# A change to a kernel

A Trainium2 kernel in raw Bass. Each change is traced through the code before it is run; then its result is given, and at the end why.

## The inputs

From the reference program:

~~~python
kernel_name = 'mk_audio_tower_d1_tok_audfeat768_r4_4d8de6'
~~~

The reference program's inputs, by name, type and shape:

~~~text
x: float32 [64, 125, 192]
L0_tok_w: float32 [192, 192]
L0_attn_w_qkv: float32 [192, 576]
L0_attn_b_qkv: float32 [576]
L0_attn_w_l: float32 [12, 12]
L0_attn_b_l: float32 [12]
L0_attn_w_w: float32 [12, 12]
L0_attn_b_w: float32 [12]
L0_attn_w_proj: float32 [192, 192]
L0_attn_b_proj: float32 [192]
L0_ffn_gate_weight: float32 [16, 192]
L0_ffn_Wg: float32 [16, 768, 192]
L0_ffn_Wu: float32 [16, 768, 192]
L0_ffn_Wd: float32 [16, 192, 768]
L0_ffn_Ws_g: float32 [384, 192]
L0_ffn_Ws_u: float32 [384, 192]
L0_ffn_Ws_d: float32 [192, 384]
~~~

## The kernel

This version passes the check below. Parts that the changes do not touch are left out, as marked.

~~~python
from contextlib import ExitStack, contextmanager
import concourse.bass as bass
from concourse import mybir
ALU = mybir.AluOpType
ACT = mybir.ActivationFunctionType
AX = mybir.AxisListType
F32 = mybir.dt.float32
F32R = mybir.dt.float32r
BF16 = mybir.dt.bfloat16
I32 = mybir.dt.int32
U32 = mybir.dt.uint32
BATCH, FRAMES, C = 64, 125, 192
POOL = 2
WIN = (FRAMES - POOL) // POOL + 1
HEADS = 12
HD = C // HEADS
# ... lines 17 to 19 left out
TOKENS = BATCH * WIN
# ... lines 21 to 23 left out
KC = 2
HC = C // KC
SEQS = 2
TT = SEQS * WIN
TILES = TOKENS // TT
HALF = HEADS // 2
PAIRS = HEADS // 2
SECOND = 64
SP_ = SECOND + WIN
# ... lines 33 to 40 left out
VR = 2 * WIN + 1
# ... lines 42 to 46 left out
SLOTS = CAP // GROUP
HI = CAP // 16
LO = 16
# ... lines 50 to 56 left out
def count_ge(eng, sem, value):
    if isinstance(value, int) and value <= 0:
        return
    eng.wait_ge(sem, value)
def live(i, off):
    return not isinstance(i, int) or 0 <= i + off < TILES
def upto(t, off):
    if isinstance(t, int):
        return min(t + off + 1, TILES)
    return t + (off + 1)
# ... lines 67 to 78 left out
def audio_tower(nc, xT, xp, w_tok, w_qkv, b_qkv, w_l, b_l, w_w, b_w, w_proj, b_proj,
# ... lines 80 to 84 left out
    with ExitStack() as ctx:
        ctx.enter_context(nc.allow_non_contiguous_dma(reason="layout of small tables"))
        def sb(name, shape, dt=F32, scope=ctx):
            return scope.enter_context(nc.sbuf_tensor(name, shape, dt))
        def sem(name):
# ... lines 90 to 96 stand in the diff
        hn2T = sb("hn2T", [HC, KC, TOKENS], F32, ffn_in)
        ffn_in.close()
# ... lines 99 to 110 left out
        before = sb("before", [128, 128])
# ... lines 112 to 116 left out
        att = ExitStack()
        w_tok_sb = sb("w_tok_sb", [HC, KC, C], scope=att)
        w_qkv_sb = sb("w_qkv_sb", [HC + 1, KC, 3 * C], scope=att)
        w_proj_sb = sb("w_proj_sb", [HC + 1, KC, C], scope=att)
        mix_in = sb("mix_in", [HC, KC, HEADS], scope=att)
        mix_out = sb("mix_out", [VR, PAIRS, HEADS], scope=att)
        bl_row = sb("bl_row", [HC + 1, HEADS], scope=att)
        minus_half = sb("minus_half", [TT, 1], scope=att)
# ... lines 125 to 132 stand in the diff
        rstd2 = [sb(f"rstd2_{p}", [TT, 1], scope=att) for p in range(2)]
# ... lines 134 to 142 stand in the diff
        prob = [sb(f"prob{p}", [SP_, HEADS, WIN], scope=att) for p in range(2)]
        probT_both = sb("probT", [VR, 2, PAIRS, SP_], scope=att)
        probT = [probT_both[:, p] for p in range(2)]
        o_sb = [sb(f"o_sb{p}", [SP_, C], scope=att) for p in range(2)]
        oT = [sb(f"oT{p}", [HC + 1, KC, TT], scope=att) for p in range(2)]
        row = [sb(f"row{p}", [TT, ROW], scope=att) for p in range(2)]
# ... lines 149 to 181 left out
        hot.close()
        w_hi = [sb(f"w_hi{p}", [128, 2, 2, F_EXP], F32R) for p in range(2)]
# ... lines 184 to 191 stand in the diff
        ps_hT = bank[6][0:HC, 0:KC * TT].rearrange("p (k n) -> p k n", k=KC)
        ps_pool = bank[6][0:TT, 256:256 + C]
        ps_o = bank[7][0:SP_, 0:C]
        ps_oT = bank[7][0:HC, 0:KC * SP_].rearrange("p (k n) -> p k n", k=KC)
        ps_r = bank[7][0:TT, 256:256 + C]
        ps_g, ps_u, ps_y, ps_x = bank[0:2], bank[2:4], bank[4:6], bank[6:8]
# ... lines 198 to 200 left out
        mix_out_loaded = sem("mix_out_loaded")
        proj_loaded = sem("proj_loaded")
        ffn_loaded = sem("ffn_loaded")
        const_pool = sem("const_pool")
# ... lines 205 to 210 stand in the diff
        var1_ready = sem("var1_ready")
        rstd1_ready = sem("rstd1_ready")
        hn_ready = sem("hn_ready")
        hnT_mm = sem("hnT_mm")
        hnT_ready = sem("hnT_ready")
        qk_mm = sem("qk_mm")
        v_mm = sem("v_mm")
        q_ready = sem("q_ready")
        k_ready = sem("k_ready")
        v_ready = sem("v_ready")
        ks0_ready = sem("ks0_ready")
        ks1_ready = sem("ks1_ready")
        vs0_ready = sem("vs0_ready")
        vs1_ready = sem("vs1_ready")
        s_mm = sem("s_mm")
        max_ready = sem("max_ready")
        recip_ready = sem("recip_ready")
        o_ready = sem("o_ready")
        oT_mm = sem("oT_mm")
        hsum_ready = sem("hsum_ready")
        exp_done = sem("exp_done")
        prob_ready = sem("prob_ready")
        pt_mm = sem("pt_mm")
        probT_ready = sem("probT_ready")
        o_mm = sem("o_mm")
        oT_ready = sem("oT_ready")
# ... lines 237 to 242 left out
        hn2T_ready = sem("hn2T_ready")
        gate_mm = sem("gate_mm")
        gate_tanh = sem("gate_tanh")
        score_ready = sem("score_ready")
        sct_mm = sem("sct_mm")
        row_ready = sem("row_ready")
# ... lines 249 to 298 left out
                     (("sp", nc.sync), ("pool", nc.gpsimd), ("pe", nc.tensor), ("dve", nc.vector))}
        def attention_over(eng):
            for s in (hn2T_ready, row_ready, gate_tanh, score_ready, prob_ready, hn2_ready, oT_ready,
                      o_ready, oT_mm, o_mm, r_mm, sct_mm, gate_mm, pt_mm, v_mm, vs0_ready, vs1_ready, ks0_ready,
                      ks1_ready, probT_ready, rstd2_ready, exp_done, hn2T_mm):
# ... lines 304 to 314 stand in the diff
                return 32 * ((t + off - p) // 2 + 1)
            return 16 * t + 16 * (off - p + 2)
        def apart(eng):
            eng.sem_inc(own_waits[eng.engine], 1)
        block = ctx.enter_context(nc.Block())
        @block.sync
        def _(sp):
# ... lines 322 to 328 stand in the diff
            halves = "(k p) n -> p k n"
            load_x(0, 0)
            sp.dma_start(w_tok_sb[:], w_tok.rearrange(halves, k=KC)).then_inc(tok_loaded, 16)
            load_x(1, 1)
            sp.dma_start(w_qkv_sb[0:HC], w_qkv.rearrange(halves, k=KC)).then_inc(qkv_loaded, 16)
            sp.dma_start(w_qkv_sb[HC:HC + 1, 0, :], b_qkv).then_inc(qkv_loaded, 16)
            for half in range(2):
                sp.dma_start(mix_out[half * WIN:(half + 1) * WIN],
                             w_w.rearrange("(j a) g -> a j g", a=2)[half:half + 1].to_broadcast([WIN, PAIRS, HEADS])
                             ).then_inc(mix_out_loaded, 16)
            sp.dma_start(mix_out[VR - 1:VR], b_w.unsqueeze(1).to_broadcast([1, PAIRS, HEADS])
                         ).then_inc(mix_out_loaded, 16)
            sp.dma_start(w_proj_sb[0:HC], w_proj.rearrange(halves, k=KC)).then_inc(proj_loaded, 16)
            sp.dma_start(w_proj_sb[HC:HC + 1, 0, :], b_proj).then_inc(proj_loaded, 16)
            def load_ffn():
                sp.dma_start(w_gate_sb[:], w_gate.rearrange(halves, k=KC)).then_inc(ffn_loaded, 16)
                sp.dma_start(wsg_sb[:], wsg.rearrange(halves, k=KC)).then_inc(ffn_loaded, 16)
                sp.dma_start(wsu_sb[:], wsu.rearrange(halves, k=KC)).then_inc(ffn_loaded, 16)
# ... lines 347 to 358 left out
            def step(i, par):
                if live(i, -3):
                    t, p = i - 3, (par + 1) % 2
                    sp.wait_ge(row_ready, upto(t, 0))
                    apart(sp)
                    sp.dma_start(rows_dram[bass.ds(t * TT, TT), :], row[p][:]).then_inc(row_stored[p], 16)
                    sp.dma_start(score_dram[:, bass.ds(t * TT, TT)], scoreT[p][:]).then_inc(row_stored[p], 16)
# ... lines 366 to 405 left out
        def _(pool):
            def routing_tables(n):
# ... lines 408 to 423 left out
                else:
                    pool.iota(iota_t[:], [[1, TILES], [0, EXPERTS]], base=0, channel_multiplier=0,
                              allow_small_or_imprecise_dtypes=True).then_inc(const_pool, 1)
            pool.memset(ident[:], 0.0).then_inc(const_pool, 1)
            pool.memset(minus_half[:], -0.5).then_inc(const_pool, 1)
            pool.memset(probT_both[:], 1.0).then_inc(const_pool, 1)
# ... lines 430 to 455 stand in the diff
                    t, p = i + 2, par
                    pool.wait_ge(var1_ready, upto(t, 0))
                    count_ge(pool, hn_ready, upto(t, -2))
                    pool.tensor_tensor(rstd1[p][:], stats1[:, 8:9], minus_half[:], ALU.pow).then_inc(rstd1_ready, 1)
                if isinstance(i, int) and i >= LOOP_TO:
                    each = -(-TABLE_STEPS // (TILES - LOOP_TO))
# ... lines 462 to 466 left out
            for l in range(LO - LO_DVE):
                pool.wait_ge(hot_lo_ready, l + 1)
                pool.tensor_tensor(hot_id[:, 0, l, :], hot_id[:, 0, l, :], iota_t[:].rearrange("p t e -> p (t e)"),
                                   ALU.mult).then_inc(hot_tile_ready, 1)
# ... lines 471 to 484 left out
            def scatter(e, p):
# ... lines 486 to 492 left out
                for j in range(GROUP):
                    pool.indirect_dma_start(out=out_rows, out_offset=bass.IndirectOffsetOnAxis(
                        ap=idx_s[p][:, j:j + 1].bitcast(U32), axis=0),
                        in_=yo[p][:, j, :], in_offset=None, compute_op=ALU.add).then_inc(scattered, 16)
# ... lines 497 to 512 left out
        def _(act):
            for k in range(KC):
                act.dma_start(mix_in[:, k, :], w_l[k * HALF:(k + 1) * HALF, :].unsqueeze(1)
                              .to_broadcast([HALF, HD, HEADS])).then_inc(mix_in_loaded, 16)
            act.dma_start(bl_row[HC:HC + 1, :], b_l).then_inc(mix_in_loaded, 16)
            act.wait_ge(const_pool, CONSTS)
            act.wait_ge(const_dve, 8)
            def exponentials(t, p, b):
# ... lines 521 to 528 stand in the diff
                    t, p = i + 1, (par + 1) % 2
                    act.wait_ge(hnT_mm, upto(t, 0))
                    count_ge(act, v_mm, upto(t, -2))
                    for k in range(KC):
                        ins = nc.scalar.copy(
                            hnT[p][0:HC, k, :, 0:2 * WIN].rearrange("p s (a m) -> p s a m", a=2),
                            ps_hT[:, k, :].rearrange("p (s m) -> p s m", s=SEQS)
                            .unsqueeze(2).to_broadcast([HC, SEQS, 2, WIN]))
# ... lines 537 to 544 stand in the diff
                if live(i, -2):
                    t = i - 2
                    act.wait_ge(hn2T_mm, upto(t, 0))
                    nc.scalar.copy(hn2T[:, :, bass.ds(t * TT, TT)], ps_hT).then_inc(hn2T_ready, 1)
# ... lines 549 to 557 stand in the diff
                    t, p = i - 3, (par + 1) % 2
                    act.wait_ge(sct_mm, upto(t, 0))
                    nc.scalar.copy(row[p][:, C:ROW], ps_sct).then_inc(row_ready, 1)
                if live(i, 1):
# ... lines 562 to 574 stand in the diff
                    count_ge(act, oT_mm, upto(t, -2))
                    nc.scalar.copy(o_sb[p][:], ps_o).then_inc(o_ready, 1)
                if live(i, -2):
# ... lines 578 to 582 left out
                    nc.scalar.activation(scoreT[p][:], ps_gate, ACT.Tanh, scale=0.5).then_inc(gate_tanh, 1)
                if live(i, -1):
# ... lines 585 to 587 left out
                    for s in range(SEQS):
                        ins = nc.scalar.copy(oT[p][0:HC, :, s * WIN:(s + 1) * WIN],
                                             ps_oT[:, :, s * SECOND:s * SECOND + WIN])
                    ins.then_inc(oT_ready, 1)
                if live(i, 0):
# ... lines 593 to 602 stand in the diff
                    nc.scalar.activation(scoreT[p][:], scoreT[p][:], ACT.Copy, bias=0.5, scale=0.5
                                         ).then_inc(score_ready, 1)
# ... lines 605 to 616 left out
            def split_high(e, p, m):
                act.wait_ge(in_loaded, 48 * e + 48)
                count_ge(act, u_mm, FC_EXP * (e - 1))
                nc.scalar.copy(w_hi[p][:, m], raw_in[:, m]).then_inc(w_hi_ready, 1)
# ... lines 621 to 625 left out
            def split_down(e, p):
                act.wait_ge(down_loaded, 16 * e + 16)
                count_ge(act, y_mm, GROUP * (e - 1))
                nc.scalar.copy(w_down[p][:, :, 0, :], raw_down[:]).then_inc(down_hi_ready, 1)
            def x_high(e, p):
                act.wait_ge(xgT_mm, e + 1)
                count_ge(act, u_mm, FC_EXP * (e - 1))
                nc.scalar.copy(x_hi[p][:], ps_x[0][0:MAIN, 0:CAP]).then_inc(x_hi_ready, 1)
                nc.scalar.copy(x_rem[p][0:REM], ps_x[1][0:REM, 0:CAP]).then_inc(x_hi_ready, 1)
# ... lines 635 to 638 left out
            def act_high(e, p, f):
# ... lines 640 to 642 left out
                nc.scalar.copy(act_hi[p][:, f, :], act_full[f % 2]).then_inc(act_hi_ready, 1)
# ... lines 644 to 671 left out
                expert(e + 1, 1)
            expert(EXPERTS - 2, 0)
# ... lines 674 to 686 stand in the diff
                dve.bn_aggr(stats[:, 6:8], stats[:, 0:6]).then_inc(seq, 1)
                dve.wait_ge(seq, n + 1)
                dve.tensor_scalar(stats[:, 8:9], stats[:, 7:8], LN_EPS, None, ALU.add).then_inc(var_ready, 1)
            def normalised(dst, src, stats, rstd):
                return dve.tensor_scalar(dst, src, stats[:, 6:7], rstd[:, 0:1], ALU.subtract, ALU.mult)
            def scaled_keys(t, p):
                if isinstance(t, int) and t < 2:
# ... lines 694 to 702 stand in the diff
                dve.memset(hnT[p][HC:HC + 1, 0, :, 0:2 * WIN], 1.0).then_inc(const_dve, 1)
                dve.memset(hnT[p][HC:HC + 1, 0, :, 2 * WIN:VR], float(WIN)).then_inc(const_dve, 1)
                dve.memset(qT[p][HC:HC + 1, 0], 1.0).then_inc(const_dve, 1)
                dve.memset(oT[p][HC:HC + 1, 0], 1.0).then_inc(const_dve, 1)
            def greatest(p, b):
                dve.tensor_reduce(minus_max[p][:, HALF * b:HALF * (b + 1)],
                                  ps_s[b][0:SP_, 0:HALF * WIN].rearrange("p (g m) -> p g m", m=WIN),
                                  AX.X, ALU.max, negate=True).then_inc(max_ready, 1)
            def step(i, par):
                tr, m = i - 2, 3 * upto(i - 2, -1)
                h_out = h_all[:, bass.ds(tr, 1), :].rearrange("p a c -> p (a c)") if live(i, -2) else None
                if live(i, -2):
                    dve.wait_ge(r_mm, upto(tr, 0))
                    dve.tensor_tensor(h_out, h_out, ps_r, ALU.add).then_inc(res_seq, 1)
                    dve.wait_ge(res_seq, m + 1)
                    apart(dve)
                    dve.bn_stats(stats2[:, 0:6], h_out).then_inc(res_seq, 1)
                if live(i, 0):
                    t, p = i, par
                    dve.wait_ge(s_mm, 2 * upto(t, -1) + 1)
                    count_ge(dve, exp_done, upto(t, -2))
# ... lines 724 to 731 stand in the diff
                if live(i, -2):
                    count_ge(dve, hn2T_mm, upto(tr, -2))
                    if not (isinstance(tr, int) and tr < 2):
                        dve.wait_ge(row_stored[par], stored_of(tr, par, -2))
# ... lines 736 to 778 stand in the diff
            pipeline(dve, step)
            attention_over(dve)
# ... lines 781 to 785 left out
            def try_bits(s):
# ... lines 787 to 789 left out
                for k, unused in enumerate((above, equal, picked)):
                    dve.tensor_scalar(unused[:], score[:], cand[:, k:k + 1].bitcast(F32), 0.0, ALU.is_ge, ALU.add,
                                      accum_out=count[:, k:k + 1]).then_inc(counted, 1)
# ... lines 793 to 802 left out
            def shared_act(n, b, p, f):
                dve.wait_ge(sh_silu, n + 1)
                dve.wait_ge(sh_u_mm, n + 1)
                dve.tensor_tensor(act_sh[p][:, f, :], silu[b][:], ps_u[b][:, 0:GT], ALU.mult).then_inc(sh_act, 1)
            def shared_out(g, p, half):
                dve.wait_ge(sh_y_mm, 2 * g + half + 1)
                dve.tensor_tensor(base[p][:, 2 * half:2 * half + 2, :],
                                  h_all[:, bass.ds(GROUP * g + 2 * half, 2), :],
                                  ps_y[half][0:TT, 0:2 * C].rearrange("p (j c) -> p j c", c=C),
                                  ALU.add).then_inc(sh_base, 1)
# ... lines 813 to 842 left out
            dve.tensor_scalar(above[:], score[:], thr_f, 0.0, ALU.is_gt, ALU.add,
                              accum_out=totals[:, 0:1]).then_inc(route_seq, 1)
            dve.tensor_scalar(equal[:], score[:], thr_f, 0.0, ALU.is_equal, ALU.add,
                              accum_out=totals[:, 1:2]).then_inc(totals_ready, 1)
            dve.wait_ge(totals_ready, 1)
            dve.tensor_tensor_scan(scan[:], equal[:], zeros[:], 0.0, ALU.add, ALU.add).then_inc(route_seq, 1)
            def route(k):
                if k == 1:
# ... lines 851 to 854 left out
                    dve.tensor_tensor(room[:, 1:2], room[:, 0:1], ps_x[0][:, 3:4],
                                      ALU.subtract).then_inc(route_seq, 1)
                    dve.wait_ge(route_seq, 4)
                    dve.scalar_tensor_tensor(out=equal[:], in0=scan[:], scalar=room[:, 1:2], in1=equal[:],
                                             op0=ALU.is_le, op1=ALU.mult).then_inc(route_seq, 1)
                    dve.wait_ge(route_seq, 5)
                    dve.tensor_tensor(picked[:], above[:], equal[:], ALU.add).then_inc(route_seq, 1)
# ... lines 862 to 866 left out
                if k == 4:
                    dve.wait_ge(sel_mm, 1)
                    dve.scalar_tensor_tensor(out=above[:], in0=scan[:], scalar=ps_x[0][:, 4:5], in1=picked[:],
                                             op0=ALU.add, op1=ALU.mult).then_inc(pos_ready, 1)
# ... lines 871 to 884 left out
            def one_hot(k):
# ... lines 886 to 890 left out
                for h in range(4 * k, min(4 * k + 4, HI)):
                    ins = dve.tensor_scalar(hot_hi[:, h, :], pos_hi[:], float(h), None, ALU.is_equal)
# ... lines 893 to 940 left out
            def expert_out(e, p, j):
# ... lines 942 to 947 left out
                dve.tensor_scalar(scaled[:], y[:, 0:C], top[p][:, j:j + 1], None, ALU.mult).then_inc(scaled_ready, 1)
                dve.wait_ge(scaled_ready, GROUP * e + (j + 1))
                dve.scalar_tensor_tensor(out=yo[p][:, j, :], in0=y[:, C:2 * C], scalar=top[p][:, j:j + 1],
                                         in1=scaled[:], op0=ALU.mult, op1=ALU.add).then_inc(yo_ready, 1)
            def expert_act(e, f):
# ... lines 953 to 955 left out
                dve.tensor_tensor(act_full[f % 2], silu[f % 2][:], ps_u[f % 2][:, 0:CAP],
                                  ALU.mult).then_inc(act_ready, 1)
            def act_low(e, p, f):
# ... lines 959 to 961 left out
                dve.tensor_tensor(act_lo[p][:, f, :], act_full[f % 2], act_hi[p][:, f, :].bitcast(F32),
                                  ALU.subtract).then_inc(act_lo_ready, 1)
# ... lines 964 to 1006 left out
        def _(pe):
# ... lines 1008 to 1010 left out
            def product(out, pairs, sync=None):
                for n, (lhsT, rhs) in enumerate(pairs):
                    ins = nc.tensor.matmul(out, lhsT, rhs, start=(n == 0), stop=(n == len(pairs) - 1))
                return ins
            def mixed_scores(p, b):
                g0 = HALF * b
                for s in range(SEQS):
# ... lines 1018 to 1020 left out
                    ins = product(ps_s[b][at, 0:HALF * WIN].rearrange("p (g m) -> p g m", m=WIN), [
                        (qT[p][0:HC + 1, 0, rows], ks[p][0:HC + 1, 0, g0:g0 + HALF, keys]),
                        (qT[p][0:HC, 1, rows], ks[p][0:HC, 1, g0:g0 + HALF, keys])])
                ins.then_inc(s_mm, 1)
            def step(i, par):
                if live(i, 0):
                    t, p = i, par
# ... lines 1028 to 1034 stand in the diff
                    t, p = i + 1, (par + 1) % 2
                    pe.wait_ge(hn_ready, upto(t, 0))
                    pe.wait_ge(pool_tanh, upto(t, 0))
                    for k in range(KC):
                        ins = nc.tensor.transpose(ps_hT[:, k, :], hn[p][:, k * HC:(k + 1) * HC], ident[0:TT, 0:TT])
                    ins.then_inc(hnT_mm, 1)
                if live(i, 0):
                    mixed_scores(par, 1)
                if live(i, 1):
                    t, p = i + 1, (par + 1) % 2
                    pe.wait_ge(hnT_ready, upto(t, 0))
                    if isinstance(t, int) and t == 0:
# ... lines 1047 to 1052 stand in the diff
                            (w_qkv_sb[0:HC + 1, 0, cols], hnT[p][0:HC + 1, 0, :, 0:WIN]),
                            (w_qkv_sb[0:HC, 1, cols], hnT[p][0:HC, 1, :, 0:WIN])])
                    ins.then_inc(qk_mm, 1)
                if live(i, -2):
# ... lines 1057 to 1060 left out
                    for k in range(KC):
                        ins = nc.tensor.transpose(ps_hT[:, k, :], row[p][:, k * HC:(k + 1) * HC], ident[0:TT, 0:TT])
                    ins.then_inc(hn2T_mm, 1)
                if live(i, -3):
                    t, p = i - 3, (par + 1) % 2
                    pe.wait_ge(score_ready, upto(t, 0))
                    count_ge(pe, row_ready, upto(t, -1))
                    count_ge(pe, res_seq, 3 * upto(t, 1))
                    apart(pe)
                    nc.tensor.transpose(ps_sct, scoreT[p][:], ident[0:EXPERTS, 0:EXPERTS]).then_inc(sct_mm, 1)
                if live(i, 1):
# ... lines 1072 to 1077 stand in the diff
                        ins = product(ps_v[:, s, :], [(lhs[0], w_qkv_sb[0:HC + 1, 0, cols]),
                                                      (lhs[1], w_qkv_sb[0:HC, 1, cols])])
                    ins.then_inc(v_mm, 1)
# ... lines 1081 to 1087 stand in the diff
                if live(i, -1):
                    t, p = i - 1, (par + 1) % 2
                    pe.wait_ge(probT_ready, upto(t, 0))
                    pe.wait_ge(vs0_ready, upto(t, 0))
                    pe.wait_ge(vs1_ready, upto(t, 0))
# ... lines 1093 to 1095 left out
                    for j in range(PAIRS):
                        for s in range(SEQS):
                            n = VR if j == 0 else 2 * WIN
                            at = slice(s * SECOND, s * SECOND + (SECOND, WIN)[s])
                            ins = nc.tensor.matmul(ps_o[at, :], probT[p][0:n, j, at], vs[p][0:n, s, j, :],
                                                   start=(j == 0), stop=(j == PAIRS - 1))
                    ins.then_inc(o_mm, 1)
                if live(i, -2):
                    t = i - 2
                    pe.wait_ge(hn2T_ready, upto(t, 0))
                    if isinstance(t, int) and t == 0:
# ... lines 1107 to 1113 stand in the diff
                    t, p = i - 1, (par + 1) % 2
                    pe.wait_ge(o_ready, upto(t, 0))
                    for k in range(KC):
                        ins = nc.tensor.transpose(ps_oT[:, k, :], o_sb[p][:, k * HC:(k + 1) * HC],
                                                  ident[0:SP_, 0:SP_])
                    ins.then_inc(oT_mm, 1)
                if live(i, 0):
                    t, p = i, par
                    pe.wait_ge(prob_ready, upto(t, 0))
                    count_ge(pe, probT_ready, upto(t, -1))
                    for j in range(PAIRS):
                        ins = nc.tensor.transpose(ps_pt[j // 3][0:2 * WIN, (j % 3) * SP_:(j % 3 + 1) * SP_],
                                                  prob[p][:, 2 * j:2 * j + 2, :].rearrange("p h m -> p (h m)"),
                                                  ident[0:SP_, 0:SP_])
                    ins.then_inc(pt_mm, 1)
                if live(i, -1):
                    t, p = i - 1, (par + 1) % 2
                    pe.wait_ge(oT_ready, upto(t, 0))
                    if isinstance(t, int) and t == 0:
                        pe.wait_ge(proj_loaded, 32)
                    count_ge(pe, res_seq, 3 * upto(t, -1))
# ... lines 1135 to 1143 stand in the diff
                count_ge(pe, sh_act, n - 1)
                product(banks[b][:, 0:GT], [(w[:, k, cols], hn2T[:, k, bass.ds(g * GT, GT)])
                                            for k in range(KC)]).then_inc(done, 1)
            def shared_down(g, p, half):
                pe.wait_ge(sh_act, FC_SH * g + FC_SH)
                count_ge(pe, sh_base, 2 * g + half - 1)
                for j in range(2 * half, 2 * half + 2):
                    ins = product(ps_y[half][0:TT, (j % 2) * C:(j % 2 + 1) * C],
                                  [(act_sh[p][:, f, j * TT:(j + 1) * TT], wsd_sb[:, f, :]) for f in range(FC_SH)])
                ins.then_inc(sh_y_mm, 1)
# ... lines 1154 to 1184 left out
            def route(k):
# ... lines 1186 to 1195 left out
                if k == 4:
                    pe.wait_ge(pos_ready, 1)
                    for j in range(GROUP):
                        ins = nc.tensor.transpose(ps_x[1][0:TT, j * 128:(j + 1) * 128],
                                                  above[:, j * TT:(j + 1) * TT], ident[:])
                    ins.then_inc(posT_mm, 1)
# ... lines 1202 to 1207 left out
            for e in range(EXPERTS):
                for t in range(TILES):
                    te = t * EXPERTS + e
                    ins = nc.tensor.matmul(ps_x[0][0:HI, e * 2 * LO:(e + 1) * 2 * LO], hot_hi[:, :, te],
                                           hot_id[:, :, :, te].rearrange("p a l -> p (a l)"),
                                           start=(t == 0), stop=(t == TILES - 1))
            ins.then_inc(ids_mm, 1)
# ... lines 1215 to 1217 left out
            def turn_in(e, p):
                pe.wait_ge(gathered[p], 32 * e - 32 * p + 64)
                count_ge(pe, x_lo_ready, 2 * e)
                for k, cols in ((0, slice(0, MAIN)), (1, slice(MAIN, C))):
                    for j in range(GROUP):
                        ins = nc.tensor.transpose(ps_x[k][0:cols.stop - cols.start, j * SLOTS:(j + 1) * SLOTS],
                                                  xg[p][:, j, cols], ident[0:SLOTS, 0:SLOTS])
                ins.then_inc(xgT_mm, 1)
# ... lines 1226 to 1235 left out
            def expert_down(e, p):
                pe.wait_ge(act_lo_ready, FC_EXP * e + FC_EXP)
                pe.wait_ge(down_lo_ready, DOWN_PIECES * (e + 1))
                for j in range(GROUP):
                    count_ge(pe, yo_ready, GROUP * e + (j - 1))
                    slots = slice(j * SLOTS, (j + 1) * SLOTS)
                    for f in range(FC_EXP):
                        nc.tensor.matmul(ps_y[j % 2][0:SLOTS, 0:2 * C], act_hi[p][:, f, slots],
                                         w_down[p][:, f].rearrange("p a c -> p (a c)"), start=(f == 0), stop=False)
                        ins = nc.tensor.matmul(ps_y[j % 2][0:SLOTS, C:2 * C], act_lo[p][:, f, slots],
# ... lines 1246 to 1309 left out
~~~

## The check

Each version is built for the chip and then run in the instruction-level simulator with its race detector on. The run must end, and the outputs must be finite and agree with the reference within bounds. A version can fail by a data race, a semaphore race, a deadlock, NaN or inf, wrong values, a read of memory that it has not written, or a refusal by the build. The simulator fills memory that was never written with NaN and refuses most reads of bytes that still belong to an earlier tile.

## Change 1, to the kernel above

~~~diff
--- before.py
+++ after.py
@@ -90,7 +90,9 @@
             return ctx.enter_context(nc.semaphore(name))
         def sems(name, n=2):
             return [sem(f"{name}{i}") for i in range(n)]
-        bank = [ctx.enter_context(nc.psum_tensor(f"bank{i}", [128, 512], F32)) for i in range(8)]
+        pair = [ctx.enter_context(nc.psum_tensor(f"bank{2 * i}_{2 * i + 1}", [128, 2, 512], F32)) for i in range(2)]
+        bank = [pair[i // 2][:, i % 2] for i in range(4)]
+        bank += [ctx.enter_context(nc.psum_tensor(f"bank{i}", [128, 512], F32)) for i in range(4, 8)]
         ident = sb("ident", [128, 128])
         ffn_in = ExitStack()
         h_all = sb("h_all", [TT, TILES, C], F32, ffn_in)
@@ -125,8 +127,7 @@
         xT_in = [sb(f"xT_in{p}", [HC, KC, POOL, TT], scope=att) for p in range(2)]
         xp_in = [sb(f"xp_in{p}", [TT, POOL, C], scope=att) for p in range(2)]
         dT = [sb(f"dT{p}", [HC, KC, TT], scope=att) for p in range(2)]
-        tanh_d = [sb(f"tanh_d{p}", [TT, C], scope=att) for p in range(2)]
-        diff = sb("diff", [TT, C], scope=att)
+        diff = [sb(f"diff{p}", [TT, C], scope=att) for p in range(2)]
         stats1 = sb("stats1", [TT, 12], scope=att)
         stats2 = sb("stats2", [TT, 12], scope=att)
         rstd1 = [sb(f"rstd1_{p}", [TT, 1], scope=att) for p in range(2)]
@@ -134,9 +135,9 @@
         hn = [sb(f"hn{p}", [TT, C], scope=att) for p in range(2)]
         hnT = [sb(f"hnT{p}", [HC + 1, KC, SEQS, VR], scope=att) for p in range(2)]
         qT = [sb(f"qT{p}", [HC + 1, KC, TT], scope=att) for p in range(2)]
-        kT = [sb(f"kT{p}", [HC, KC, TT], scope=att) for p in range(2)]
+        kT = [sb(f"kT{p}", [HC, TT], scope=att) for p in range(2)]
         ks = [sb(f"ks{p}", [HC + 1, KC, HEADS, TT], scope=att) for p in range(2)]
-        v_sb = [sb(f"v_sb{p}", [VR, SEQS, C], scope=att) for p in range(2)]
+        v_sb = [sb(f"v_sb{p}", [VR, C], scope=att) for p in range(2)]
         vs = [sb(f"vs{p}", [VR, SEQS, PAIRS, C], scope=att) for p in range(2)]
         minus_max = [sb(f"minus_max{p}", [SP_, HEADS], scope=att) for p in range(2)]
         ssum = [sb(f"ssum{p}", [SP_, HEADS], scope=att) for p in range(2)]
@@ -184,8 +185,10 @@
         w_lo = [sb(f"w_lo{p}", [128, 2, 2, F_EXP], F32R) for p in range(2)]
         w_down = [sb(f"w_down{p}", [128, FC_EXP, 2, C], F32R) for p in range(2)]
         ps_s = [bank[0], bank[1]]
+        ps_s_both = pair[0][0:SP_, :, 0:HALF * WIN].rearrange("p b (g m) -> p b g m", m=WIN)
         ps_gate = bank[0][0:EXPERTS, 372:372 + TT]
         ps_pt = [bank[2], bank[3]]
+        ps_pt_both = pair[1][0:2 * WIN, :, 0:3 * SP_].rearrange("p b (a n) -> p b a n", a=3)
         ps_qk = bank[4][0:HC, 0:4 * TT].rearrange("p (a n) -> p a n", a=4)
         ps_v = bank[5][0:VR, 0:SEQS * C].rearrange("p (s c) -> p s c", s=SEQS)
         ps_sct = bank[7][0:TT, 448:448 + EXPERTS]
@@ -205,6 +208,7 @@
         const_dve = sem("const_dve")
         x_loaded = sems("x_loaded")
         dT_ready = sem("dT_ready")
+        diff_ready = sem("diff_ready")
         pool_mm = sem("pool_mm")
         pool_tanh = sem("pool_tanh")
         pool_seq = sem("pool_seq")
@@ -304,11 +308,11 @@
                 eng.wait_ge(s, TILES)
             for s in row_stored:
                 eng.wait_ge(s, 32 * (TILES // 2))
-        def scale_values(eng, p, s):
+        def scale_values(eng, p, s, values):
             shape = [VR, PAIRS, HEADS, HD]
             return eng.tensor_tensor(
                 vs[p][:, s, 0:PAIRS, :].rearrange("p j (g d) -> p j g d", d=HD),
-                v_sb[p][:, s, :].rearrange("p (g d) -> p g d", d=HD).unsqueeze(1).to_broadcast(shape),
+                values.rearrange("p (g d) -> p g d", d=HD).unsqueeze(1).to_broadcast(shape),
                 mix_out[:].unsqueeze(3).to_broadcast(shape), ALU.mult)
         def stored_of(t, p, off):
             if isinstance(t, int):
@@ -322,7 +326,9 @@
             def load_x(t, p):
                 count_ge(sp, dT_ready, upto(t, -2))
                 apart(sp)
-                count_ge(sp, pool_seq, 5 * upto(t, -2))
+                count_ge(sp, diff_ready, upto(t, -2))
+                apart(sp)
+                count_ge(sp, pool_seq, 4 * upto(t, -2))
                 apart(sp)
                 sp.dma_start(xT_in[p][:], xT[t]).then_inc(x_loaded[p], 16)
                 sp.dma_start(xp_in[p][:], xp[t]).then_inc(x_loaded[p], 16)
@@ -430,26 +436,40 @@
             pool.wait_ge(const_pool, 3)
             pool.affine_select(out=ident[:], in_=ident[:], compare_op=ALU.not_equal, fill=1.0,
                                base=0, pattern=[[-1, 128]], channel_multiplier=1).then_inc(const_pool, 1)
+            def loaded_of(t, p):
+                return 32 * ((t - p) // 2 + 1) if isinstance(t, int) else 16 * t + 16 * (2 - p)
             def step(i, par):
                 if live(i, -2):
                     t, p = i - 2, par
                     pool.wait_ge(var2_ready, upto(t, 0))
                     count_ge(pool, hn2_ready, upto(t, -2))
                     pool.tensor_tensor(rstd2[p][:], stats2[:, 8:9], minus_half[:], ALU.pow).then_inc(rstd2_ready, 1)
+                if live(i, 3):
+                    t, p = i + 3, (par + 1) % 2
+                    pool.wait_ge(x_loaded[p], loaded_of(t, p))
+                    apart(pool)
+                    count_ge(pool, pool_mm, upto(t, -2))
+                    apart(pool)
+                    pool.tensor_tensor(dT[p][:], xT_in[p][:, :, 0, :], xT_in[p][:, :, 1, :],
+                                       ALU.subtract).then_inc(dT_ready, 1)
+                    count_ge(pool, pool_seq, 4 * upto(t, -2))
+                    apart(pool)
+                    pool.tensor_tensor(diff[p][:], xp_in[p][:, 0, :], xp_in[p][:, 1, :],
+                                       ALU.subtract).then_inc(diff_ready, 1)
                 if live(i, 0):
                     t, p = i, par
                     if isinstance(t, int) and t == 0:
                         pool.wait_ge(mix_out_loaded, 16 * 3)
                     pool.wait_ge(v_ready, upto(t, 0))
                     count_ge(pool, o_mm, upto(t, -2))
-                    scale_values(pool, p, 0).then_inc(vs0_ready, 1)
+                    scale_values(pool, p, 0, v_sb[p][:]).then_inc(vs0_ready, 1)
                 if live(i, 1):
                     t, p = i + 1, (par + 1) % 2
                     if isinstance(t, int) and t == 0:
                         pool.wait_ge(mix_in_loaded, 16 * (KC + 1))
                     pool.wait_ge(k_ready, upto(t, 0))
                     count_ge(pool, s_mm, 2 * upto(t, -2))
-                    pool.tensor_tensor(ks[p][0:HC, 1], kT[p][:, 1, :].unsqueeze(1).to_broadcast([HC, HEADS, TT]),
+                    pool.tensor_tensor(ks[p][0:HC, 1], kT[p][:].unsqueeze(1).to_broadcast([HC, HEADS, TT]),
                                        mix_in[:, 1, :].unsqueeze(2).to_broadcast([HC, HEADS, TT]),
                                        ALU.mult).then_inc(ks1_ready, 1)
                 if live(i, 2):
@@ -521,8 +541,9 @@
                 act.wait_ge(max_ready, 2 * upto(t, -1) + (b + 1))
                 for g in range(HALF):
                     h = HALF * b + g
-                    ins = nc.scalar.activation(prob[p][:, h, :], ps_s[b][0:SP_, g * WIN:(g + 1) * WIN], ACT.Exp,
-                                               bias=minus_max[p][:, h:h + 1], accum_out=ssum[p][:, h:h + 1])
+                    scores = ps_s[b][0:SP_, g * WIN:(g + 1) * WIN]
+                    ins = nc.scalar.activation(scores, scores, ACT.Exp, bias=minus_max[p][:, h:h + 1],
+                                               accum_out=ssum[p][:, h:h + 1])
                 return ins
             def step(i, par):
                 if live(i, 1):
@@ -537,8 +558,7 @@
                     ins.then_inc(hnT_ready, 1)
                 if live(i, 0):
                     t, p = i, par
-                    count_ge(act, pt_mm, upto(t, -2))
-                    count_ge(act, recip_ready, upto(t, -2))
+                    count_ge(act, prob_ready, upto(t, -2))
                     exponentials(t, p, 0)
                 if live(i, 0):
                     exponentials(i, par, 1).then_inc(exp_done, 1)
@@ -549,9 +569,8 @@
                 if live(i, 1):
                     t, p = i + 1, (par + 1) % 2
                     act.wait_ge(qk_mm, upto(t, 0))
-                    count_ge(act, ks0_ready, upto(t, -2))
                     count_ge(act, ks1_ready, upto(t, -2))
-                    nc.scalar.copy(kT[p][:], ps_qk[:, 2:4, :]).then_inc(k_ready, 1)
+                    nc.scalar.copy(kT[p][:], ps_qk[:, 3, :]).then_inc(k_ready, 1)
                     count_ge(act, s_mm, 2 * upto(t, -2))
                     nc.scalar.mul(qT[p][0:HC], ps_qk[:, 0:2, :], float(HD) ** -0.5).then_inc(q_ready, 1)
                 if live(i, -3):
@@ -562,13 +581,10 @@
                     t, p = i + 1, (par + 1) % 2
                     act.wait_ge(v_mm, upto(t, 0))
                     count_ge(act, vs0_ready, upto(t, -2))
-                    count_ge(act, vs1_ready, upto(t, -2))
-                    nc.scalar.copy(v_sb[p][:], ps_v).then_inc(v_ready, 1)
+                    nc.scalar.copy(v_sb[p][:], ps_v[:, 0, :]).then_inc(v_ready, 1)
                 if live(i, 2):
-                    t, p = i + 2, par
-                    act.wait_ge(pool_mm, upto(t, 0))
-                    count_ge(act, pool_seq, 5 * upto(t, -2))
-                    nc.scalar.activation(tanh_d[p][:], ps_pool, ACT.Tanh, scale=0.5).then_inc(pool_tanh, 1)
+                    act.wait_ge(pool_mm, upto(i + 2, 0))
+                    nc.scalar.activation(ps_pool, ps_pool, ACT.Tanh, scale=0.5).then_inc(pool_tanh, 1)
                 if live(i, -1):
                     t, p = i - 1, (par + 1) % 2
                     act.wait_ge(o_mm, upto(t, 0))
@@ -593,10 +609,8 @@
                     t, p = i, par
                     act.wait_ge(pt_mm, upto(t, 0))
                     count_ge(act, o_mm, upto(t, -2))
-                    for b in range(2):
-                        ins = nc.scalar.copy(probT[p][0:2 * WIN, 3 * b:3 * b + 3, :],
-                                             ps_pt[b][0:2 * WIN, 0:3 * SP_].rearrange("p (a n) -> p a n", a=3))
-                    ins.then_inc(probT_ready, 1)
+                    nc.scalar.copy(probT[p][0:2 * WIN].rearrange("p (b a) n -> p b a n", b=2), ps_pt_both
+                                   ).then_inc(probT_ready, 1)
                 if live(i, -2):
                     t, p = i - 2, par
                     act.wait_ge(gate_tanh, upto(t, 0))
@@ -674,13 +688,6 @@
             expert(EXPERTS - 1, 1, last=True)
         @block.vector
         def _(dve):
-            def loaded_of(t, p):
-                return 32 * ((t - p) // 2 + 1) if isinstance(t, int) else 16 * t + 16 * (2 - p)
-            def difference(t, p):
-                dve.wait_ge(x_loaded[p], loaded_of(t, p))
-                count_ge(dve, pool_mm, upto(t, -2))
-                dve.tensor_tensor(dT[p][:], xT_in[p][:, :, 0, :], xT_in[p][:, :, 1, :],
-                                  ALU.subtract).then_inc(dT_ready, 1)
             def variance(stats, seq, n, var_ready):
                 dve.wait_ge(seq, n)
                 apart(dve)
@@ -694,9 +701,9 @@
                     dve.wait_ge(mix_in_loaded, 16 * (KC + 1))
                     dve.tensor_copy(ks[p][HC:HC + 1, 0], bl_row[HC:HC + 1, :].unsqueeze(2)
                                     .to_broadcast([1, HEADS, TT]))
-                dve.wait_ge(k_ready, upto(t, 0))
+                dve.wait_ge(qk_mm, upto(t, 0))
                 count_ge(dve, s_mm, 2 * upto(t, -2))
-                dve.tensor_tensor(ks[p][0:HC, 0], kT[p][:, 0, :].unsqueeze(1).to_broadcast([HC, HEADS, TT]),
+                dve.tensor_tensor(ks[p][0:HC, 0], ps_qk[:, 2, :].unsqueeze(1).to_broadcast([HC, HEADS, TT]),
                                   mix_in[:, 0, :].unsqueeze(2).to_broadcast([HC, HEADS, TT]),
                                   ALU.mult).then_inc(ks0_ready, 1)
             for p in range(2):
@@ -724,8 +731,11 @@
                     greatest(p, 0)
                 if live(i, -2):
                     variance(stats2, res_seq, m + 2, var2_ready)
-                if live(i, 3):
-                    difference(i + 3, (par + 1) % 2)
+                if live(i, 1):
+                    t, p = i + 1, (par + 1) % 2
+                    dve.wait_ge(hnT_ready, upto(t, 0))
+                    dve.tensor_reduce(hnT[p][0:HC, :, :, VR - 1], hnT[p][0:HC, :, :, 0:WIN], AX.X,
+                                      ALU.add).then_inc(hsum_ready, 1)
                 if live(i, 0):
                     dve.wait_ge(s_mm, 2 * upto(i, 0))
                     greatest(par, 1)
@@ -736,43 +746,37 @@
                     dve.wait_ge(rstd2_ready, upto(tr, 0))
                     normalised(row[par][:, 0:C], h_out, stats2, rstd2[par]).then_inc(hn2_ready, 1)
                 if live(i, 1):
-                    t, p = i + 1, (par + 1) % 2
-                    dve.wait_ge(hnT_ready, upto(t, 0))
-                    dve.tensor_reduce(hnT[p][0:HC, :, :, VR - 1], hnT[p][0:HC, :, :, 0:WIN], AX.X,
-                                      ALU.add).then_inc(hsum_ready, 1)
-                tp, n = i + 2, 5 * upto(i + 2, -1)
-                h_in = h_all[:, bass.ds(tp, 1), :].rearrange("p a c -> p (a c)") if live(i, 2) else None
-                if live(i, 2):
-                    dve.wait_ge(x_loaded[par], loaded_of(tp, par))
-                    dve.tensor_tensor(diff[:], xp_in[par][:, 0, :], xp_in[par][:, 1, :],
-                                      ALU.subtract).then_inc(pool_seq, 1)
-                if live(i, 0):
-                    dve.wait_ge(v_ready, upto(i, 0))
-                    if isinstance(i, int) and i == 0:
-                        dve.wait_ge(mix_out_loaded, 16 * 3)
-                    count_ge(dve, o_mm, upto(i, -2))
-                    scale_values(dve, par, 1).then_inc(vs1_ready, 1)
+                    scaled_keys(i + 1, (par + 1) % 2)
                 if live(i, 0):
                     dve.wait_ge(exp_done, upto(i, 0))
                     dve.reciprocal(ssum[par][:], ssum[par][:]).then_inc(recip_ready, 1)
                     dve.wait_ge(recip_ready, upto(i, 0))
-                    dve.tensor_tensor(prob[par][:], prob[par][:],
-                                      ssum[par][:].unsqueeze(2).to_broadcast([SP_, HEADS, WIN]),
-                                      ALU.mult).then_inc(prob_ready, 1)
-                if live(i, 1):
-                    scaled_keys(i + 1, (par + 1) % 2)
+                    count_ge(dve, pt_mm, upto(i, -2))
+                    dve.tensor_tensor(prob[par][:].rearrange("p (b g) m -> p b g m", b=2), ps_s_both,
+                                      ssum[par][:].rearrange("p (b g) -> p b g", b=2).unsqueeze(3)
+                                      .to_broadcast([SP_, 2, HALF, WIN]), ALU.mult).then_inc(prob_ready, 1)
+                tp, n = i + 2, 4 * upto(i + 2, -1)
+                h_in = h_all[:, bass.ds(tp, 1), :].rearrange("p a c -> p (a c)") if live(i, 2) else None
                 if live(i, 2):
+                    dve.wait_ge(diff_ready, upto(tp, 0))
+                    dve.wait_ge(pool_tanh, upto(tp, 0))
+                    dve.scalar_tensor_tensor(out=diff[par][:], in0=ps_pool, scalar=1.0, in1=diff[par][:],
+                                             op0=ALU.add, op1=ALU.mult).then_inc(pool_seq, 1)
                     dve.wait_ge(pool_seq, n + 1)
-                    dve.wait_ge(pool_tanh, upto(tp, 0))
-                    dve.scalar_tensor_tensor(out=diff[:], in0=tanh_d[par][:], scalar=1.0, in1=diff[:],
-                                             op0=ALU.add, op1=ALU.mult).then_inc(pool_seq, 1)
+                    dve.scalar_tensor_tensor(out=h_in, in0=diff[par][:], scalar=0.5, in1=xp_in[par][:, 1, :],
+                                             op0=ALU.mult, op1=ALU.add).then_inc(pool_seq, 1)
                     dve.wait_ge(pool_seq, n + 2)
-                    dve.scalar_tensor_tensor(out=h_in, in0=diff[:], scalar=0.5, in1=xp_in[par][:, 1, :],
-                                             op0=ALU.mult, op1=ALU.add).then_inc(pool_seq, 1)
-                    dve.wait_ge(pool_seq, n + 3)
                     apart(dve)
                     dve.bn_stats(stats1[:, 0:6], h_in).then_inc(pool_seq, 1)
-                    variance(stats1, pool_seq, n + 4, var1_ready)
+                    variance(stats1, pool_seq, n + 3, var1_ready)
+                if live(i, 1):
+                    t, p = i + 1, (par + 1) % 2
+                    dve.wait_ge(v_mm, upto(t, 0))
+                    if isinstance(t, int) and t == 0:
+                        dve.wait_ge(mix_out_loaded, 16 * 3)
+                    count_ge(dve, o_mm, upto(t, -2))
+                    scale_values(dve, p, 1, ps_v[:, 1, :]).then_inc(vs1_ready, 1)
+                if live(i, 2):
                     count_ge(dve, hnT_mm, upto(tp, -2))
                     dve.wait_ge(rstd1_ready, upto(tp, 0))
                     normalised(hn[par][:], h_in, stats1, rstd1[par]).then_inc(hn_ready, 1)
@@ -1028,7 +1032,7 @@
                     pe.wait_ge(q_ready, upto(t, 0))
                     pe.wait_ge(ks0_ready, upto(t, 0))
                     pe.wait_ge(ks1_ready, upto(t, 0))
-                    count_ge(pe, exp_done, upto(t, -1))
+                    count_ge(pe, prob_ready, upto(t, -1))
                     count_ge(pe, gate_tanh, upto(t, -3))
                     mixed_scores(p, 0)
                 if live(i, 1):
@@ -1047,6 +1051,7 @@
                         pe.wait_ge(qkv_loaded, 32)
                     count_ge(pe, q_ready, upto(t, -1))
                     count_ge(pe, k_ready, upto(t, -1))
+                    count_ge(pe, ks0_ready, upto(t, -1))
                     for a in range(4):
                         cols = slice(a * HC, (a + 1) * HC)
                         ins = product(ps_qk[:, a, :], [
@@ -1072,6 +1077,7 @@
                     t, p = i + 1, (par + 1) % 2
                     pe.wait_ge(hsum_ready, upto(t, 0))
                     count_ge(pe, v_ready, upto(t, -1))
+                    count_ge(pe, vs1_ready, upto(t, -1))
                     for s in range(SEQS):
                         cols = slice(2 * C, 3 * C)
                         lhs = [hnT[p][0:n, k, s] for k, n in ((0, HC + 1), (1, HC))]
@@ -1081,7 +1087,7 @@
                 if live(i, 2):
                     t, p = i + 2, par
                     pe.wait_ge(dT_ready, upto(t, 0))
-                    count_ge(pe, pool_tanh, upto(t, -1))
+                    count_ge(pe, pool_seq, 4 * upto(t, -1))
                     count_ge(pe, hnT_ready, upto(t, -1))
                     count_ge(pe, hn2T_ready, upto(t, -4))
                     product(ps_pool, [(dT[p][:, k, :], w_tok_sb[:, k, :]) for k in range(KC)]).then_inc(pool_mm, 1)
@@ -1107,7 +1113,7 @@
                         pe.wait_ge(ffn_loaded, 64)
                     count_ge(pe, gate_tanh, upto(t, -1))
                     if live(i, 0):
-                        pe.wait_ge(exp_done, upto(i, 0))
+                        pe.wait_ge(prob_ready, upto(i, 0))
                     product(ps_gate, [(w_gate_sb[:, k, :], hn2T[:, k, bass.ds(t * TT, TT)])
                                       for k in range(KC)]).then_inc(gate_mm, 1)
                 if live(i, -1):
@@ -1135,9 +1141,10 @@
                     product(ps_r, [(oT[p][0:HC + 1, 0, :], w_proj_sb[0:HC + 1, 0, :]),
                                    (oT[p][0:HC, 1, :], w_proj_sb[0:HC, 1, :])]).then_inc(r_mm, 1)
             pipeline(pe, step)
-            for done in (exp_done, gate_tanh, probT_ready, q_ready, k_ready, v_ready, pool_tanh, hn2T_ready,
-                         hnT_ready, o_ready, oT_ready, row_ready):
+            for done in (prob_ready, gate_tanh, probT_ready, q_ready, k_ready, ks0_ready, v_ready, vs1_ready,
+                         hn2T_ready, hnT_ready, o_ready, oT_ready, row_ready):
                 pe.wait_ge(done, TILES)
+            pe.wait_ge(pool_seq, 4 * TILES)
             pe.wait_ge(res_seq, 3 * TILES)
             def shared_in(g, n, b, f, w, banks, done):
                 cols = slice(f * 128, (f + 1) * 128)
~~~

### Trace

**Step 1. Hunks.**
- PSUM: banks 0-1 and 2-3 become `pair[0]`, `pair[1]`, each [128, 2, 512]; banks 4-7 stay single.
- SBUF: `tanh_d` goes, `diff` becomes two, `kT` is [HC, TT], `v_sb` is [VR, C].
- Views `ps_s_both`, `ps_pt_both`; new semaphore `diff_ready`.
- `scale_values` takes its value operand.
- SP `load_x`: waits `diff_ready`, and 4 rather than 5 `pool_seq` counts per tile.
- Pool: gains dT and diff for tile i+3; `ks[1]` reads the smaller `kT`.
- ACT: exp and tanh in place in PSUM; `kT` from `ps_qk[:, 3]`, `v_sb` from `ps_v[:, 0]`; one two-bank copy to `probT`.
- DVE: reordered; reads `ps_qk[:, 2]`, `ps_v[:, 1]`, `ps_s_both`, `ps_pool`.
- PE: waits move to `prob_ready`, `ks0_ready`, `vs1_ready`, `pool_seq`; tail waits change.

**Step 2. Shapes and legality.** WIN = 62, TT = 124, SP_ = 126, HALF = 6, VR = 125. `ps_s_both` spans 372 columns of each bank; `ps_gate` starts at 372 and ends at 496, so they are disjoint. `ps_pt_both` is 3 × 126 = 378 columns per bank; PE writes bank j // 3 at (j % 3) * 126, and `"p (b a) n -> p b a n"` gives the same j order. PSUM is 2 × 4 KiB + 4 × 2 KiB = 16 KiB. The Trainium skill says one instruction may read several PSUM banks. Every in-place ACT write is fp32. Each changed DVE instruction has at most one PSUM tensor input (`ps_s_both` with `ssum`, `ps_v` with `mix_out`, `ps_qk` with `mix_in`, `ps_pool` with `diff`). Pool touches only SBUF. SBUF shrinks.

**Step 3. Is the count of 4 right?** `pool_seq` increments per tile: the (tanh+1)*diff product, the h_in sum, `bn_stats`, and `bn_aggr` inside `variance`. With n = 4*upto(i+2, -1) = 4(i+2), the waits are n+1, n+2, then `variance(..., n + 3, ...)`, which waits n+3 and then n+4. Tile 0 (i = -2): n = 0, waits 1, 2, 3, 4. Tile 5: n = 20, ends at 24. The last ends at 4 * TILES, the value the PE tail awaits. It agrees.

**Step 4. Input buffers.** Pool waits `loaded_of(t, p)`: tile 0 needs 32, tile 2 needs 64, both DMAs of a load. DVE reads `xp_in[par][:, 1, :]` without an `x_loaded` wait; is it covered? `diff_ready` ≥ t+1 comes from the Pool instruction issued after that wait, so yes. Reuse in `load_x(t)`: `dT_ready` ≥ t-1 frees `xT_in`, `diff_ready` ≥ t-1 frees the first half of `xp_in`, `pool_seq` ≥ 4(t-1) the second half. `dT` is overwritten after `pool_mm` ≥ t-1, `diff[p]` after `pool_seq` ≥ 4(t-1). Each covers tile t-2.

**Step 5. Scores in place (banks 0, 1).** PE `mixed_scores(p, 0)` waits `prob_ready` ≥ t, so tile t-1 has been multiplied out of both banks. `greatest(p, 0)` precedes `max_ready`, which ACT awaits before writing bank 0; DVE may then read bank 1 while ACT writes bank 0: different banks. DVE's multiply waits `exp_done`, `recip_ready` and `pt_mm` ≥ t-1 for `prob[p]`. `ssum[p]` is rewritten after `prob_ready` ≥ t-1, which covers tile t-2. The gate matmul into bank 0 waits `prob_ready` ≥ i+1, and the next scores wait `gate_tanh` ≥ i-1, tile i-2, just that gate. Ordered.

**Step 6. Bank 6.** ACT tanh writes `ps_pool` after `pool_mm`; DVE reads after `pool_tanh`. Does the next PE write pass DVE's read? The hnT transpose of step i+1 waits `hn_ready` ≥ i+3, tile i+2, which DVE increments after reading `ps_pool` of tile i+2. The next pool product waits `pool_seq` 4*upto(t, -1). Transposes of hn2T follow the same `hn_ready` on PE, and the pool product waits `hnT_ready` and `hn2T_ready` of the current step. No overlap.

**Step 7. Banks 4 and 5.** PE refills `ps_qk` after `q_ready`, `k_ready`, `ks0_ready` ≥ t, and `ps_v` after `v_ready`, `vs1_ready` ≥ t: both readers are covered. Are the two readers ordered against each other? ACT waits `qk_mm` and copies `ps_qk[:, 3, :]`; DVE waits `qk_mm` and reads `ps_qk[:, 2, :]`. The printed lines do not order these two, nor ACT's `ps_v[:, 0]` against DVE's `ps_v[:, 1]`. The Trainium skill says that two engines in one bank and quadrant collide, reads against reads included. So on silicon this is a hazard. Both are reads of disjoint, settled data, so in the simulator no value changes and there is no read-write or write-write pair; it fails only if the detector counts read-read bank overlap. This stays open as the main risk.

**Step 8. Deadlock, middle trip i = 10.** PE a: scores(10,0) needs ks0(10), ks1(10), q(10), prob(9), all from step 9. PE b: hn(11), DVE step 9. ACT copies hnT(11), so DVE's hsum, now before `greatest(par, 1)`, can go; PE's second scores do not wait on it. PE d needs hnT(11), ks0(10). DVE scaled_keys needs qk(11). Exp then gives `exp_done`(10) and `prob_ready`(10). PE g: hsum(11), v(10), vs1(10). PE h: dT(12) from Pool step 9, `pool_seq` 48 = tiles 0-11 from DVE step 9. ACT tanh(12) follows v(11) and pool(12); DVE's diff product awaits it. DVE vs1(11) waits v_mm(11) and `o_mm` ≥ 10, tile 9; PE's o(9) stands after h and needs only older values in the printed waits. Finally rstd1(12): Pool step 10 needs x(13), v(10), k(11), var1(12), all available. No cycle.

**Step 9. Where does SP issue the load Pool wants?** That line is left out. The printed store of tile i-3 opens SP's step and needs `row_ready`, which ACT gives in step i after its exponentials. The old DVE awaited x(i+3) before `greatest(par, 1)`, which those exponentials need. A load of i+3 behind that store would have closed a cycle already, so x(i+3) must be issued sooner. At t-2 = i+1 its `pool_seq` wait is met in DVE step i-1. First trips: tiles 0 and 1 are loaded up front; Pool takes dT(0) at -3 and dT(1) at -2, tile 2 needs `pool_seq` 4 from DVE's step -2.

**Step 10. Remaining reuse.** `kT` now has Pool as its only reader, guarded by `ks1_ready`; `v_sb` likewise by `vs0_ready`. `vs[p][:, 1]` for t waits `o_mm` ≥ t-1, and `ks[0]` waits `s_mm` ≥ 2(t-1). `mix_out_loaded` moved with t == 0 to step -1; SP issues those loads before its steps. Last trip: at i = TILES the gate skips its wait under `live(i, 0)`, but PE already waited `prob_ready` ≥ TILES at step TILES-1. The PE tail covers every bank reader: `ks0_ready`, `vs1_ready`, `prob_ready`, `pool_seq`. `attention_over` still lists both scaled-key and scaled-value semaphores, freeing `kT` and `v_sb`.

**Step 11. Values.** (tanh + 1) * diff * 0.5 + second frame is unchanged arithmetic; exp, sum and the reciprocal product are the same with fp32 kept in PSUM. No changed range.

**Step 12. Weighing.** Counts, buffer reuse and cross-engine order hold. The riskiest new access is DVE's `ps_qk[:, 2, :]` and `ps_v[:, 1, :]` beside ACT's reads of the same banks; against PE's refill it is closed by `count_ge(pe, ks0_ready, upto(t, -1))` and `count_ge(pe, vs1_ready, upto(t, -1))`. Only a detector that flags simultaneous reads of a bank would turn it into a failure (B). The forecast is a pass, with that reservation.

Verdict before the run: it passes the check (chance of passing: 70 in 100).

### Result

The version failed with a data race.

~~~text
PsumBankConflict: PSUM bank conflict (core 0): Activation READ(bank4) and the earlier DVE READ(bank4) both use PSUM bank 4, partitions 0-31, and nothing orders them: the earlier instruction is DVE instruction #17 and engine Activation is only synchronized with DVE instructions through #14.
Prior Instruction I-1979 : DVE TensorTensor wait:S[qk_mm]>=1 out=[dt.float32@ks0_set:[[2976, 96], [1, 1488]]] in=[dt.float32@bank4_set+248:[[512, 96], [0, 12], [1, 124]], dt.float32@mix_in_set:[[24, 96], [1, 12], [0, 124]]] op=AluOpType.mult  update:S[ks0_ready]++1
Current Instruction I-1037 : ACT TensorCopy wait:S[qk_mm]>=1 out=[dt.float32@kT0_set:[[124, 96], [1, 124]]] in=[dt.float32@bank4_set+372:[[512, 96], [1, 124]]]  update:S[k_ready]++1
~~~

## Trying a fix

Step 7 found this fault: its unordered `ps_qk` readers are ACT's `kT` copy and DVE's #17 in the message, both waiting `qk_mm` >= 1. Its `ps_v` pair lacks a direct wait too; there ACT must go first, since DVE awaits `pool_tanh` before `vs1_ready`.

~~~diff
--- before.py
+++ after.py
@@ -570,4 +570,5 @@
                     t, p = i + 1, (par + 1) % 2
                     act.wait_ge(qk_mm, upto(t, 0))
+                    act.wait_ge(ks0_ready, upto(t, 0))
                     count_ge(act, ks1_ready, upto(t, -2))
                     nc.scalar.copy(kT[p][:], ps_qk[:, 3, :]).then_inc(k_ready, 1)
@@ -772,5 +773,5 @@
                 if live(i, 1):
                     t, p = i + 1, (par + 1) % 2
-                    dve.wait_ge(v_mm, upto(t, 0))
+                    dve.wait_ge(v_ready, upto(t, 0))
                     if isinstance(t, int) and t == 0:
                         dve.wait_ge(mix_out_loaded, 16 * 3)
~~~

`ks0_ready` puts both ACT reads of bank 4 after DVE's; `v_ready` puts DVE's read of bank 5 after ACT's, also at i = TILES - 2, where no `pool_tanh` wait precedes it. Deadlock is the new risk: `scaled_keys` needs no later ACT result of that step, and ACT's `v_sb` copy needs only older `vs0_ready`. Banks 0, 1 and 6 are ordered in the printed lines; left-out waits keep some doubt. Chance of passing: 83 in 100.

The patched version passed the check.

The run confirms the bank 4 order; the bank 5 hunk was not tested alone, and the patched version was not run on a chip. It cures the fault, giving up the overlap of ACT's `kT` copy and `qT` scaling with DVE's key product. The forecast's "needs only older `vs0_ready`" is false: ACT's `v_sb` copy also waits for the current tile's `v_mm`.

## Why change 1 failed

The PSUM page of the Trainium skill and the message give the rule: two engines may not use one bank and 32-partition quadrant at once, reads and disjoint columns included. Before the change DVE read `kT` and `v_sb` in SBUF after `k_ready` and `v_ready`, so in the steps of this pipeline, of these two engines, only ACT read banks 4 and 5.

The chip is exposed too: the page measured ScalarE-read with VectorE-read raising `PSUM_COLLISION`, with mostly wrong reads, when the streams overlapped.

The trace in hindsight. Step 7 named both pairs and cited the rule that reads collide with reads, then set it aside: "in the simulator no value changes and there is no read-write or write-write pair". It left open whether the detector counts such an overlap, and the forecast then took the side that it does not, without support. It also passed over ACT's other read of bank 4, `ps_qk[:, 0:2, :]`, which nothing printed orders against DVE's read either. With the rule that it cited, the missing order was enough to forecast a failure.

Step 12 then said that cross-engine order holds, which is false for bank 4 and, at the last tile, for bank 5, and ranked the hazard as a reservation. The lines that it named, `count_ge(pe, ks0_ready, upto(t, -1))` and its `vs1_ready` partner, do close the reads against PE's refill, as it says, but they do not order ACT against DVE.

Step 7 overstated the bank 5 pair. While `live(i, 2)` holds, DVE waits for `pool_tanh` of tile i+2 before it reads `ps_v[:, 1, :]`, and ACT issues that tanh after its copy of `ps_v[:, 0, :]`, so the two are ordered. Only for the last tile, where that wait is skipped, do the printed lines leave the pair unordered; whether the check would have reported it was not run. The patched version orders the pair at every tile.

To carry over. When a change gives a PSUM bank a new reader, as where an operand no longer comes from its SBUF copy, check that waits, direct or through other instructions, order that reader against every access by another engine to that bank and quadrant, disjoint columns and pure reads included. A wait by the refilling matmul on both readers does not do it.
